# A change to a kernel

A Trainium2 kernel in raw Bass. Each change is traced through the code before it is run; then its result is given, and at the end why.

## The inputs

From the reference program:

~~~python
kernel_name = 'mk_decoder_preln_d2_seqx_r8_11ed19'
~~~

The reference program's inputs, by name, type and shape:

~~~text
x: float32 [8, 256, 128]
ctx_1024: float32 [8, 256, 128]
L0_attn_Wp: float32 [128, 384]
L0_attn_bp: float32 [384]
L0_attn_Wu: float32 [128, 128]
L0_attn_bu: float32 [128]
L0_attn_Wo: float32 [128, 128]
L0_attn_bo: float32 [128]
L0_xattn_igate_kernel: float32 [384, 4]
L0_xattn_igate_bias: float32 [4]
L0_xattn_fgate_kernel: float32 [384, 4]
L0_xattn_fgate_bias: float32 [4]
L0_xattn_rms_scale: float32 [32]
L0_ffn_waff: float32 [8, 128]
L0_ffn_W1: float32 [8, 128, 512]
L0_ffn_b1: float32 [8, 512]
L0_ffn_W2: float32 [8, 512, 128]
L0_ffn_b2: float32 [8, 128]
L0_ffn_affinity_threshold: float32 []
L1_attn_Wg: float32 [128, 128]
L1_attn_bg: float32 [128]
L1_attn_Wv: float32 [128, 128]
L1_attn_bv: float32 [128]
L1_attn_Wd: float32 [128, 128]
L1_attn_bd: float32 [128]
L1_xattn_wq: float32 [128, 128]
L1_xattn_wk: float32 [128, 128]
L1_xattn_wv: float32 [128, 128]
L1_xattn_wo: float32 [128, 128]
L1_ffn_w12: float32 [8, 512, 128]
L1_ffn_w3: float32 [8, 128, 256]
L1_ffn_gate_w: float32 [8, 128]
~~~

## The kernel

This version passes the check below. Parts that the changes do not touch are left out, as marked.

~~~python
import itertools
from contextlib import ExitStack
import numpy as np
import concourse.bass as bass
from concourse import mybir
F32 = mybir.dt.float32
BF16 = mybir.dt.bfloat16
I32 = mybir.dt.int32
ALU = mybir.AluOpType
ACT = mybir.ActivationFunctionType
AX = mybir.AxisListType
B, S, D = 8, 256, 128
P = 128
T = B * S // P
C = 4
CT = T // C
CW = CT * P
BC = CW // S
NH = 4
HD = D // NH
R = B * NH
E = 8
FK = 4
GH = 2
NA = 16
AD = 8
NP = B * NA
# ... lines 28 to 31 left out
OG = P // OW
SETS = -(-NP // 3)
# ... lines 34 to 39 left out
C_SLOTS = T + E - 1
C_GROUPS = -(-C_SLOTS // CT)
# ... lines 42 to 54 stand in the diff
                        ("gq", 8), ("gk", 8), ("gv", 8), ("gbias", 1), ("thr", 1), ("rms", HD), ("bo", D),
                        ("waffT", E), ("gateT", E), ("b2", D), ("prio", E), ("one_row", 1), ("half", 2)):
        COLS[name] = (at, width)
        at += width
    return at
# ... lines 60 to 67 stand in the diff
        def sb(name, shape, dt=F32):
            return es.enter_context(nc.sbuf_tensor(name, shape, dt))
# ... lines 70 to 76 stand in the diff
        ctxT = sb("ctxT", [P, T * P])
        ones = sb("ones", [P, P])
# ... lines 79 to 95 left out
        offset = sb("offset", [P, T])
        power = sb("power", [P, 2])
        scan_room = sb("scan_room", [P, 5, 2 * CW])
        gate, tnh, decay, drive, state = (scan_room[:, i, :].rearrange("p (n c) -> p n c", n=2) for i in range(5))
        zpad = sb("zpad", [P, 2, 68 * B])
        gkv = sb("gkv", [P, 8])
        sel_room = sb("sel_room", [P, R * P])
# ... lines 103 to 126 left out
        w_room = sb("w_room", [P, 2 * E * FK * P])
        w1 = w_room[:, 0:E * FK * P].rearrange("p (e f) -> p e f", e=E)
        w2 = w_room[:, E * FK * P:].rearrange("p (e k d) -> p e k d", e=E, k=FK)
        h_room = sb("h_room", [P, 2 * FK * CW])
# ... lines 131 to 142 left out
        rden = sb("rden", [P, T, E])
        aff = sb("aff", [P, T, E])
        amax = sb("amax", [P, T])
        eq = sb("eq", [P, T, E])
        pri = sb("pri", [P, T, E])
        pm = sb("pm", [P, T])
        oh = sb("oh", [P, T, E])
# ... lines 150 to 159 left out
        disp = sb("disp", [P, T, E])
        ndisp = sb("ndisp", [P, T, E])
        sums = scan_room[:, 4, :]
        size = sb("size", [P, E])
        tiles_of = sb("tiles_of", [P, E])
        tile_end = sb("tile_end", [P, E])
        shift = sb("shift", [P, E])
        row_of = sb("row_of", [P, T])
        position = sb("position", [P, E])
        gap = sb("gap", [P, E])
        to_row = sb("to_row", [P, T], I32)
        from_row = sb("from_row", [P, T], I32)
        passed = sums[:, 4 * E * T:4 * E * T + MAX_SLOTS * E].rearrange("p (n e) -> p n e", e=E)
        expert_f = sb("expert_f", [P, MAX_SLOTS])
# ... lines 174 to 179 stand in the diff
        G0 = scan_room[:, 2, :].rearrange("p (e d) -> p e d", d=D)
        b1_now = scan_room[:, 1, 0:2 * FK].rearrange("p (n k) -> p n k", n=2)
# ... lines 182 to 190 left out
        OT = sb("OT", [P, 2, 2 * P])
# ... lines 192 to 204 stand in the diff
        f_p = sb("f_p", [P, T])
        KT = w_room[:].rearrange("p (m s) -> p m s", s=S)
        QT = [room.rearrange("p (m s) -> p m s", s=S) for room in (h_room[:], sel_room[:])]
# ... lines 208 to 214 stand in the diff
            return psum[:, first * 512:(first + n) * 512].rearrange("p (r c) -> p r c", c=512)
        v_d = nc.dram_tensor("v_rows", (B, 2, P, D), F32, kind="Internal").ap()
# ... lines 217 to 224 stand in the diff
            a, w = COLS[name]
            return small[:, a:a + w]
        def cst(name):
            a, w = CONST[name]
            return const[:, a:a + w]
        ident = cst("ident")
# ... lines 231 to 300 left out
        c_totals = sem("c_totals")
# ... lines 302 to 308 stand in the diff
        c_h = sem("c_h")
# ... lines 310 to 316 stand in the diff
        d_xn = sem("d_xn")
# ... lines 318 to 330 left out
        e_turn = sem("e_turn")
# ... lines 332 to 334 left out
        e_j = sem("e_j")
# ... lines 336 to 338 left out
        e_read = sem("e_read")
# ... lines 340 to 345 left out
        f_zero = sem("f_zero")
        f_top = sem("f_top")
        f_d = sem("f_d")
# ... lines 349 to 355 stand in the diff
        f_mul = sem("f_mul")
        f_y = sem("f_y")
        f_yc = sem("f_yc")
# ... lines 359 to 392 left out
        def batch_at(step, offset):
            for b in range(B):
                if step == last_set(NA // OG * (b + 1) - 1) + offset:
                    return b
            return None
# ... lines 398 to 414 stand in the diff
                    return h, step - behind - start
            return None
        def turn_at(step):
            for h, start in enumerate(SLOT_START):
                g, left = divmod(step - start + 3, CT)
                if step == start - 1:
                    return h, 0
                if left == 0 and 0 < g < F_GROUPS[h]:
                    return h, g
            return None
        def group_tiles(h, g):
            return g * CT, min((g + 1) * CT, F_SLOTS[h])
        ACT_LOADS = (1, 3, 5, 7)
        def region_tile(tile):
# ... lines 429 to 452 stand in the diff
        by_dve = ("t", "group", "y", "gate", "route")
        def fill_bank(f):
            return ps[6 + f % 2]
        def read_count(f):
            mine = fills[f][0] in by_dve
            return sum((kind in by_dve) == mine for kind, _ in fills[:f + 1])
        def wait_read(eng, f):
            eng.wait_ge(e_read if fills[f][0] in by_dve else e_turned, read_count(f))
        block = es.enter_context(nc.Block())
        @block.sync
        def _(sp):
# ... lines 464 to 474 left out
            sp.dma_start(sel_room[0:3 * R, 0:R * P // 2], sel_in).then_inc(s_sel, 16)
# ... lines 476 to 479 left out
            sp.dma_start(w2, w2_in).then_inc(s_w2, 16)
# ... lines 481 to 494 stand in the diff
                if n not in ACT_LOADS:
                    tile = sp.value_load(tile_of[0:1, n:n + 1], min_val=0, max_val=E * T - 1)
                    sp.dma_start(xg[:, n, :], region_tile(tile)).then_inc(slot_load[n // CT], 16)
# ... lines 498 to 500 left out
            for g in range(C_GROUPS):
                t0, t1 = group_rows(g)
                sp.wait_ge(c_yc, t1)
                sp.dma_start(y_d[t0 * P:t1 * P].rearrange("(t p) d -> p t d", p=P),
                             yg[:, g % C, 0:(t1 - t0) * P].rearrange("p (t d) -> p t d", d=D)).then_inc(slot_stored[g], 16)
            sp.wait_ge(d_add, C)
            sp.dma_start(w12, w12_in).then_inc(s_w12, 16)
# ... lines 508 to 522 stand in the diff
# ... lines 523 to 525 left out
# ... lines 526 to 539 stand in the diff
                sp.dma_start(rows[:, c * CT:(c + 1) * CT, :], X[:, c * CT:(c + 1) * CT, :]).then_inc(s_out, 16)
            sp.wait_ge(s_out, 16 * C)
        @block.gpsimd
        def _(pool):
            pool.memset(ones[:], 1.0)
# ... lines 545 to 551 stand in the diff
            pool.memset(vaug[:, :, :, HD:HD + 1], 1.0).then_inc(pool_const, 1)
            ln_count = [0]
            def rstd_of(c):
                ln_count[0] += 1
                pool.wait_ge(var_ready, ln_count[0])
                t0, t1 = c * CT, (c + 1) * CT
                pool.tensor_tensor(rstd[:, t0:t1], vareps[:, t0:t1], power[:, 0:1].to_broadcast([P, CT]), ALU.pow).then_inc(rstd_ready, 1)
# ... lines 559 to 616 left out
            def fetch_tokens(c, which):
                for t in which:
                    t += c * CT
                    pool.indirect_dma_start(out=XN[:, t, :], out_offset=None, in_=y_d,
                                            in_offset=bass.IndirectOffsetOnAxis(ap=from_row[:, t:t + 1], axis=0)).then_inc(token_back[c], 16)
            fetch_tokens(0, range(CT))
            for c in range(C):
# ... lines 624 to 629 left out
                if c + 1 < C:
# ... lines 631 to 636 stand in the diff
# ... lines 637 to 641 left out
# ... lines 642 to 664 stand in the diff
            ln_count = [0]
            def copy_xnt(layer):
                def one(c):
                    n = ln_count[0]
                    act.wait_ge(xnt_turned, n + 1)
                    act.activation(XNT[layer % 2][:, c * CW:(c + 1) * CW], ps[n % 2][:], ACT.Copy).then_inc(xnt_ready, 1)
# ... lines 671 to 831 left out
            for step in range(LAST):
# ... lines 833 to 859 left out
                if turn is not None:
                    f = fill_of["slots", turn]
                    n = FIRST_GROUP[turn[0]] + turn[1]
                    t0, t1 = group_tiles(*turn)
                    w = (t1 - t0) * P
                    act.wait_ge(e_turn, f + 1)
                    if n == 0:
                        act.wait_ge(e_j, SETS)
                    if n >= 2:
# ... lines 869 to 879 stand in the diff
                    act.wait_ge(f_h, n + 1)
                    if n >= 2:
# ... lines 882 to 887 stand in the diff
# ... lines 888 to 1056 left out
                pe.matmul(in_tile, cst("earlier"), chosen, start=True, stop=True)
# ... lines 1058 to 1246 left out
            def next_fill(kind, which):
                f = fill_of[kind, which]
                if f >= 2:
                    wait_read(pe, f - 2)
                return f
            for step in range(LAST):
# ... lines 1253 to 1303 left out
                if c is not None:
# ... lines 1305 to 1308 left out
                    last.then_inc(e_turn, 1)
                c = chunk_at(step, AT_GATE)
                if c is not None:
                    f = next_fill("gate", c)
                    wait_read(pe, fill_of["norm", c])
                    for i in range(CT):
# ... lines 1315 to 1337 stand in the diff
                slot = slots_at(step)
                if slot is not None:
                    h, m = slot
                    n = FIRST_SLOT[h] + m
                    wait_read(pe, fill_of["slots", (h, m // CT)])
                    pe.wait_ge(f_w, n + 1)
                    if n == 0:
                        pe.wait_ge(e_max, SETS)
# ... lines 1346 to 1351 left out
                slot = slots_at(step, 1)
# ... lines 1353 to 1368 stand in the diff
        def _(dve):
            chain = [0]
            ln_count = [0]
            def link(ins):
                chain[0] += 1
                ins.then_inc(dve_seq, 1)
                dve.wait_ge(dve_seq, chain[0])
# ... lines 1376 to 1481 left out
            dve.tensor_copy(position[:], cst("region"))
# ... lines 1483 to 1501 left out
            def first_max(dst, scores, best, tiles=slice(0, T)):
                n = tiles.stop - tiles.start
                link(dve.tensor_tensor(eq[:, tiles], scores[:, tiles], best[:, tiles].unsqueeze(2).to_broadcast([P, n, E]), ALU.is_equal))
                link(dve.tensor_tensor(pri[:, tiles], eq[:, tiles], col("prio").unsqueeze(1).to_broadcast([P, n, E]), ALU.mult))
                link(dve.tensor_reduce(pm[:, tiles], pri[:, tiles], AX.X, ALU.max))
                return dve.tensor_tensor(dst[:, tiles], pri[:, tiles], pm[:, tiles].unsqueeze(2).to_broadcast([P, n, E]), ALU.is_equal)
            def chunk_tiles(c):
                return slice(c * CT, (c + 1) * CT)
# ... lines 1510 to 1525 left out
            def places_room():
                total, running, over, place = (sums[:, k * E * T:k * E * T + E * CT] for k in range(4))
                total, running, over = (a.rearrange("p (e t) -> p e t", e=E) for a in (total, running, over))
                return total, running, over, place.rearrange("p (t e) -> p t e", e=E)
# ... lines 1530 to 1598 left out
# ... lines 1599 to 1621 stand in the diff
                link(dve.tensor_reduce(expert_f[:, 0:n], passed[:, 0:n], AX.X, ALU.add))
                link(dve.tensor_scalar(expert_f[:, 0:n], expert_f[:, 0:n], float(E - 1), None, ALU.min))
                return dve.tensor_copy(dst, expert_f[:, 0:n])
            over = sums[:, 2 * E * T:3 * E * T].rearrange("p (e t) -> p e t", e=E)
            link(dve.tensor_tensor(size[:], position[:], cst("region"), ALU.subtract))
            link(dve.tensor_tensor(over, size[:].unsqueeze(2).to_broadcast([P, E, T]),
                                   cst("tile_sizes").unsqueeze(1).to_broadcast([P, E, T]), ALU.is_gt))
# ... lines 1629 to 1635 left out
            link(dve.tensor_tensor(expert_f[:, 0:C_SLOTS], expert_f[:, 0:C_SLOTS], cst("slot")[:, 0:C_SLOTS], ALU.add))
# ... lines 1637 to 1647 left out
                dve.scalar_tensor_tensor(out=cj[:, 0, lo], in0=row[:, lo], scalar=own, in1=cst("before")[:, m:m + S][:, lo],
                                         op0=ALU.is_ge, op1=ALU.mult, accum_out=cnt[:, 0, t:t + 1])
                dve.scalar_tensor_tensor(out=cj[:, 1, hi], in0=row[:, hi], scalar=own, in1=cst("after")[:, m:m + S][:, hi],
                                         op0=ALU.is_gt, op1=ALU.mult, accum_out=cnt[:, 1, t:t + 1]).then_inc(c_cnt, 1)
# ... lines 1652 to 1677 left out
            link(dve.scalar_tensor_tensor(out=shift[:], in0=shift[:], scalar=float(P), in1=cst("region"), op0=ALU.mult, op1=ALU.subtract))
# ... lines 1679 to 1760 left out
# ... lines 1761 to 1799 stand in the diff
                    dve.wait_ge(e_i, SETS)
                if n >= 2:
                    dve.wait_ge(f_h, n - 1)
                dve.tensor_copy(w12_now[:, n % 2, :], w12[:, bass.ds(e, 1), :].rearrange("p a f -> p (a f)")).then_inc(f_w, 1)
            def best_of(u):
                n0, n = 3 * u, len(problems_of(u))
                at = n0 % (RING * OG)
                return n, first_max_of[:].rearrange("p (x w) -> p x w", w=OW)[:, at:at + n, :]
            for step in range(LAST):
# ... lines 1809 to 1858 left out
                if c is not None:
# ... lines 1860 to 1872 stand in the diff
                            f_weights(SLOT_START.index(start), m)
                slot = slots_at(step)
                if slot is not None:
# ... lines 1876 to 1878 left out
                    if n >= 2:
                        dve.wait_ge(f_y, n - 1)
                    dve.tensor_tensor(f_hS[:, n % 2, GH:, :], ps[n % 2][:, GH * P:].rearrange("p (k c) -> p k c", k=GH),
# ... lines 1882 to 1902 stand in the diff
def _constants():
    c = np.zeros((P, NCONST), np.float32)
    i = np.arange(P)
    c[:, 0:P] = np.eye(P, dtype=np.float32)
# ... lines 1907 to 1913 stand in the diff
    for h in range(2):
        before = (s[None, :] < (h * P + i)[:, None]).astype(np.float32)
# ... lines 1916 to 1941 left out
        put(name, np.concatenate([gi[n], gf[n]], axis=1))
# ... lines 1943 to 1952 left out
    rows = np.arange(3 * R)[:, None, None] % R
# ... lines 1954 to 1982 left out
~~~

## The check

Each version is built for the chip and then run in the instruction-level simulator with its race detector on. The run must end, and the outputs must be finite and agree with the reference within bounds. A version can fail by a data race, a semaphore race, a deadlock, NaN or inf, wrong values, a read of memory that it has not written, or a refusal by the build. The simulator fills memory that was never written with NaN and refuses most reads of bytes that still belong to an earlier tile.

## Change 1, to the kernel above

~~~diff
--- before.py
+++ after.py
@@ -42,13 +42,16 @@
 REGION = T * P
 RANKS_FIRST, RANKS_BETWEEN = 5, 3
 TOP = 2
-PARTS = (range(0, T - 2 * CT), range(T - 2 * CT, T - CT), range(T - CT, T))
 SLOT_DELAY = 2
-F_SLOTS = [TOP * len(part) + E - 1 for part in PARTS]
+FULL = [max(0, TOP * CT * (c + 1) - (E - 1)) for c in range(1, C - 1)]
+F_SLOTS = [FULL[0], FULL[1] - FULL[0], TOP * T + E - 1 - FULL[1]]
+PHASES = len(F_SLOTS)
 F_GROUPS = [-(-n // CT) for n in F_SLOTS]
-FIRST_SLOT = [sum(F_SLOTS[:p]) for p in range(len(PARTS) + 1)]
-FIRST_GROUP = [sum(F_GROUPS[:p]) for p in range(len(PARTS) + 1)]
+FIRST_SLOT = [sum(F_SLOTS[:p]) for p in range(PHASES + 1)]
+FIRST_GROUP = [sum(F_GROUPS[:p]) for p in range(PHASES + 1)]
 MAX_SLOTS = max([C_SLOTS] + F_SLOTS)
+SLOTS_2 = sum(F_SLOTS)
+CARRY = D + 2
 def _pack_columns():
     at = 0
     for name, width in (("bw", 1), ("bk", 1), ("bu", 1), ("bg", 1), ("bv", 1), ("bd", 1), ("b1", E * FK),
@@ -60,8 +63,9 @@
 NCOLS = _pack_columns()
 CONST = {"ident": (0, P), "neg_ji": (P, P), "neg_ij": (2 * P, P), "before": (3 * P, 2 * S), "after": (3 * P + 2 * S, 2 * S),
          "earlier": (3 * P + 4 * S, P), "tile_sizes": (4 * P + 4 * S, T),
-         "slot": (4 * P + 4 * S + T, MAX_SLOTS), "region": (4 * P + 4 * S + T + MAX_SLOTS, E)}
-NCONST = CONST["region"][0] + E
+         "slot": (4 * P + 4 * S + T, MAX_SLOTS), "region": (4 * P + 4 * S + T + MAX_SLOTS, E),
+         "token": (4 * P + 4 * S + T + MAX_SLOTS + E, T), "spare": (4 * P + 4 * S + 2 * T + MAX_SLOTS + E, SLOTS_2)}
+NCONST = CONST["spare"][0] + SLOTS_2
 def build(nc, x, ctx_in, ctxT_in, small_in, const_in, wp_in, wu_in, wo_in, w1_in, w2_in, lw_in, aw_in, sel_in, w12_in, w3_in, out):
     es = ExitStack()
     with es:
@@ -70,7 +74,8 @@
         def sem(name):
             return es.enter_context(nc.semaphore(name))
         X = sb("X", [P, T, D])
-        XN = sb("XN", [P, T, D])
+        XN_room = sb("XN", [P, T, CARRY])
+        XN = XN_room[:, :, 0:D]
         XNT = [sb(f"XNT{i}", [P, T * P]) for i in range(2)]
         small = sb("small", [P, NCOLS])
         const = sb("const", [P, NCONST])
@@ -174,6 +179,11 @@
         expert_of = sb("expert_of", [P, C_SLOTS], I32)
         tile_of = sb("tile_of", [P, C_SLOTS], I32)
         f_expert_of = sb("f_expert_of", [P, FIRST_SLOT[-1]], I32)
+        f_tile_of = sb("f_tile_of", [P, SLOTS_2], I32)
+        f_prio = sb("f_prio", [P, SLOTS_2])
+        f_dest_f = sb("f_dest_f", [P, CT])
+        f_dest_row = sb("f_dest_row", [P, SLOTS_2], I32)
+        done = sb("done", [P, E])
         f_row = sb("f_row", [P, T])
         f_rows = sb("f_rows", [P, TOP, T], I32)
         w1_now = scan_room[:, 0, :].rearrange("p (n f) -> p n f", n=2)
@@ -192,13 +202,13 @@
         w12 = scan_room[:, 0:4, :].rearrange("p a (n c) -> p (a n) c", n=2)
         w3 = ctxT[:].rearrange("p (e k d) -> p e k d", e=E, k=GH)
         f_p2 = sb("f_p2", [P, T])
-        f_xg = [XNT[1][:].rearrange("p (t d) -> p t d", d=P), h_room[:, T * P:].rearrange("p (t d) -> p t d", d=P),
-                w_room[:, 0:2 * T * P].rearrange("p (t d) -> p t d", d=P)]
+        f_xg = [room.rearrange("p (t d) -> p t d", d=CARRY)
+                for room in (XNT[1][:, 0:F_SLOTS[0] * CARRY], h_room[:, T * P:T * P + F_SLOTS[1] * CARRY], w_room[:, 0:F_SLOTS[2] * CARRY])]
         f_hS = h_room[:, 8 * P:8 * P + 4 * GH * P].rearrange("p (n k c) -> p n k c", n=2, k=2 * GH)
         f_xgT = sel_room[:, 0:2 * CW].rearrange("p (n c) -> p n c", n=2)
         w12_now = sel_room[:, 2 * CW:4 * CW].rearrange("p (n f) -> p n f", n=2)
-        f_yg = sel_room[:, 4 * CW:8 * CW].rearrange("p (n c) -> p n c", n=4)
-        f_back_rows = w_room[:, E * FK * P:].rearrange("p (j t d) -> p j t d", j=TOP, d=P)
+        f_yg = sel_room[:, 4 * CW:8 * CW].rearrange("p (n d) -> p n d", d=D)
+        f_back_rows = w_room[:, E * FK * P:].rearrange("p (t j d) -> p t j d", j=TOP, d=D)
         f_m2 = sb("f_m2", [P, T])
         f_z = sb("f_z", [P, T])
         f_e = sb("f_e", [P, T])
@@ -208,7 +218,6 @@
         QM = sb("QM", [P, AHEAD, S])
         Va = v_room[:, 0:2 * NP * (AD + 1)].rearrange("p (n d) -> p n d", d=AD + 1)
         OV = sb("OV", [P, 2, S])
-        zero_row = OV[:, 0, 0:P]
         psum = es.enter_context(nc.psum_tensor("bank", [P, 8 * 512], F32))
         ps = [psum[:, i * 512:(i + 1) * 512] for i in range(8)]
         def banks(first, n):
@@ -217,8 +226,8 @@
         o_d = nc.dram_tensor("o_rows", (T, P, D), F32, kind="Internal").ap()
         xg_d = nc.dram_tensor("slot_rows", (E * REGION, D), F32, kind="Internal").ap()
         y_d = nc.dram_tensor("slot_outputs", (C_SLOTS * P, D), F32, kind="Internal").ap()
-        f_xg_d = [nc.dram_tensor(f"part_rows{h}", (F_SLOTS[h] * P, D), F32, kind="Internal").ap() for h in range(len(PARTS))]
-        f_y_d = [nc.dram_tensor(f"part_outputs{h}", (F_SLOTS[h] * P, D), F32, kind="Internal").ap() for h in range(len(PARTS))]
+        f_xg_d = nc.dram_tensor("expert_rows", (E * REGION, CARRY), F32, kind="Internal").ap()
+        f_y_d = nc.dram_tensor("token_outputs", (SLOTS_2 * P + TOP * T * P, D), F32, kind="Internal").ap()
         def problems(rows):
             return rows.rearrange("i p (g d) -> (i p g) d", d=AD).rearrange("(n p) d -> p n d", p=P)
         def col(name):
@@ -302,7 +311,7 @@
         c_rows = sem("c_rows")
         c_expert = sem("c_expert")
         c_sent = sem("c_sent")
-        slot_load = [sem(f"slot_load{g}") for g in range(max([C_GROUPS] + F_GROUPS))]
+        slot_load = [sem(f"slot_load{g}") for g in range(C_GROUPS)]
         c_xt = sem("c_xt")
         c_xtc = sem("c_xtc")
         c_w = sem("c_w")
@@ -310,7 +319,7 @@
         c_act = sem("c_act")
         c_y = sem("c_y")
         c_yc = sem("c_yc")
-        slot_stored = [sem(f"slot_stored{g}") for g in range(max([C_GROUPS] + F_GROUPS))]
+        slot_stored = [sem(f"slot_stored{g}") for g in range(C_GROUPS)]
         token_back = [sem(f"token_back{c}") for c in range(C)]
         c_acc = sem("c_acc")
         d_proj = sem("d_proj")
@@ -349,7 +358,11 @@
         f_ex = sem("f_ex")
         f_sorted = sem("f_sorted")
         f_expert = sem("f_expert")
-        f_sent = [sem(f"f_sent{h}") for h in range(len(PARTS))]
+        f_sent = [sem(f"f_sent{c}") for c in range(C)]
+        f_load = slot_load + [sem(f"f_load{n}") for n in range(C_GROUPS, FIRST_GROUP[-1])]
+        f_dest = sem("f_dest")
+        f_out = token_back + [sem("f_out")]
+        f_back = slot_stored
         f_w = sem("f_w")
         f_h = sem("f_h")
         f_silu = sem("f_silu")
@@ -398,17 +411,14 @@
         AT_T, AT_J, AT_PV, AT_GROUP = 2, 5, 6, 7
         AT_OUT, AT_Y = 13, 14
         AT_STATS, AT_NORM, AT_XT, AT_GATE = AT_Y + 1, AT_Y + 2, AT_Y + 3, AT_Y + 4
-        AT_TOP, AT_PLACE, AT_SEND = AT_Y + 5, AT_Y + 6, AT_Y + 7
-        SLOT_START = [SETS + AT_PV + SLOT_DELAY + FIRST_SLOT[h] + h for h in range(len(PARTS))]
-        LAST = SLOT_START[-1] + F_SLOTS[-1] + 1
+        AT_TOP, AT_PLACE, AT_SEND, AT_TABLE = AT_Y + 5, AT_Y + 6, AT_Y + 7, AT_Y + 7
+        OUT_BEHIND, HALF = 6, T // 2
+        SLOT_START = [SETS + AT_PV + SLOT_DELAY + FIRST_SLOT[h] + h for h in range(PHASES)]
+        LATE_CHUNK = 2
+        LAST = SLOT_START[-1] + F_SLOTS[-1] + OUT_BEHIND
         def chunk_at(step, offset):
             b = batch_at(step, offset)
             return b // BC if b is not None and b % BC == BC - 1 else None
-        def part_at(step, offset):
-            for h, part in enumerate(PARTS):
-                if batch_at(step, offset) == part.stop * P // S - 1:
-                    return h
-            return None
         def slots_at(step, behind=0):
             for h, start in enumerate(SLOT_START):
                 if 0 <= step - behind - start < F_SLOTS[h]:
@@ -429,24 +439,28 @@
             return xg_d.rearrange("(t p) d -> p t d", p=P)[:, bass.ds(tile, 1), :].rearrange("p t d -> p (t d)")
         def c_group_size(g):
             return min(CT, C_SLOTS - g * CT)
-        def loads_of(h, g):
-            return 1 + sum(g < n for n in F_GROUPS[:h]) + (c_group_size(g) if g < C_GROUPS else 0)
-        def stores_of(h, g):
-            return 1 + sum(g < n for n in F_GROUPS[:h]) + (g < C_GROUPS)
         def part_and_group(n):
-            h = max(h for h in range(len(PARTS)) if FIRST_GROUP[h] <= n)
+            h = max(h for h in range(PHASES) if FIRST_GROUP[h] <= n)
             return h, n - FIRST_GROUP[h]
         def slot_rows_of(h, g):
             t0, t1 = group_tiles(h, g)
-            if h > 0:
-                t0, t1 = t0 + FIRST_SLOT[h] - F_SLOTS[0], t1 + FIRST_SLOT[h] - F_SLOTS[0]
-                return f_xg[2][:, t0:t1, :]
-            return f_xg[0][:, t0:t1, :] if t0 < T else f_xg[1][:, t0 - T:t1 - T, :]
+            return f_xg[h][:, t0:t1, :]
+        def loads_of(h, g):
+            n = FIRST_GROUP[h] + g
+            t0, t1 = group_tiles(h, g)
+            return (c_group_size(n) if n < C_GROUPS else 0) + t1 - t0
+        def outs_of(k):
+            return (CT if k < C else 0) + min(HALF, SLOTS_2 - k * HALF)
+        def expert_tile(tile):
+            return f_xg_d.rearrange("(t p) d -> p t d", p=P)[:, bass.ds(tile, 1), :].rearrange("p t d -> p (t d)")
+        def outputs_of(c):
+            first = SLOTS_2 * P + TOP * c * CT * P
+            return f_y_d[first:first + TOP * CT * P].rearrange("(t p j) d -> p t j d", p=P, j=TOP)
         fills = []
         for step in range(LAST):
             for kind, which in (("t", slot_at(step, AT_T)), ("pv", slot_at(step, AT_PV)), ("group", slot_at(step, AT_GROUP)),
                                 ("out", batch_at(step, AT_OUT)), ("y", batch_at(step, AT_Y)), ("norm", chunk_at(step, AT_XT)),
-                                ("gate", chunk_at(step, AT_GATE)), ("route", part_at(step, AT_PLACE)), ("slots", turn_at(step))):
+                                ("gate", chunk_at(step, AT_GATE)), ("route", chunk_at(step, AT_PLACE)), ("slots", turn_at(step))):
                 if which is not None:
                     fills.append((kind, which))
         fill_of = {f: n for n, f in enumerate(fills)}
@@ -481,14 +495,14 @@
             sp.wait_ge(pool_const, 1)
             sp.dma_start(xg_d.rearrange("(p k m) d -> p k (m d)", p=P, m=AHEAD * S // D),
                          QM[:].rearrange("p a s -> p (a s)").unsqueeze(1).to_broadcast([P, E * REGION * D // (P * AHEAD * S), AHEAD * S])).then_inc(c_zero, 16)
-            for h in range(len(PARTS)):
-                sp.dma_start(f_xg_d[h].rearrange("(t p) d -> p t d", p=P), zero_row.unsqueeze(1).to_broadcast([P, F_SLOTS[h], P])).then_inc(f_zero, 16)
             sp.dma_start(lw[:], lw_in).then_inc(s_lw, 16)
             def group_rows(g):
                 return g * CT, min((g + 1) * CT, C_SLOTS)
             for b in range(B):
                 sp.wait_ge(e_kvc, b + 1)
                 sp.dma_start(v_d[b].rearrange("i p d -> p i d"), v_tm[:, b]).then_inc(e_kvd, 16)
+            sp.dma_start(f_xg_d.rearrange("(p k m) d -> p k (m d)", p=P, m=4),
+                         QM[:].rearrange("p a s -> p (a s)")[:, 0:4 * CARRY].unsqueeze(1).to_broadcast([P, E * REGION // (4 * P), 4 * CARRY])).then_inc(f_zero, 16)
             sp.wait_ge(c_sent, 16 * T)
             sp.wait_ge(c_expert, 1)
             for n in range(C_SLOTS):
@@ -508,15 +522,14 @@
             sp.wait_ge(e_kt, 4 * C)
             sp.dma_start(w3, w3_in).then_inc(s_w3, 16)
             def load_slots(h):
-                sp.wait_ge(f_sent[h], 16 * TOP * len(PARTS[h]))
-                if h == 0:
-                    sp.wait_ge(e_j, SETS // 2 + 1)
-                else:
-                    sp.wait_ge(e_j, SETS)
-                    sp.wait_ge(e_turn, fill_of["slots", (h - 1, F_GROUPS[h - 1] - 1)] + 1)
-                for g in range(F_GROUPS[h]):
-                    t0, t1 = group_tiles(h, g)
-                    sp.dma_start(slot_rows_of(h, g), f_xg_d[h][t0 * P:t1 * P].rearrange("(t p) d -> p t d", p=P)).then_inc(slot_load[g], 16)
+                for c in range(C)[(0 if h == 0 else h + 1):h + 2]:
+                    sp.wait_ge(f_sent[c], 16 * TOP * CT)
+                sp.wait_ge(f_expert, h + 1)
+                sp.wait_ge(e_j, SETS // 2 + 1 if h < 2 else SETS)
+                for m in range(F_SLOTS[h]):
+                    n = FIRST_SLOT[h] + m
+                    tile = sp.value_load(f_tile_of[0:1, n:n + 1], min_val=0, max_val=E * T - 1)
+                    sp.dma_start(f_xg[h][:, m, :], expert_tile(tile)).then_inc(f_load[FIRST_GROUP[h] + m // CT], 16)
             for b in range(B):
                 if b == B - 1:
                     load_slots(0)
@@ -526,14 +539,12 @@
                 if b >= 2:
                     sp.wait_ge(e_turn, fill_of["out", b - 2] + 1)
                 sp.dma_start(Otm[:, b % 2], o_d[2 * b:2 * b + 2].rearrange("i p d -> p i d")).then_inc(e_ot[b % 2], 16)
-            for n in range(FIRST_GROUP[-1]):
-                if n + 2 in FIRST_GROUP[1:-1]:
-                    load_slots(FIRST_GROUP.index(n + 2))
-                h, g = part_and_group(n)
-                t0, t1 = group_tiles(h, g)
-                sp.wait_ge(f_yc, n + 1)
-                sp.dma_start(f_y_d[h][t0 * P:t1 * P].rearrange("(t p) d -> p t d", p=P),
-                             f_yg[:, n % 4, 0:(t1 - t0) * P].rearrange("p (t d) -> p t d", d=D)).then_inc(slot_stored[g], 16)
+            for h in range(1, PHASES):
+                load_slots(h)
+            for k in range(len(f_out)):
+                sp.wait_ge(f_out[k], 16 * outs_of(k))
+            for c in range(0, C, 2):
+                sp.dma_start(f_back_rows[:, c * CT:(c + 1) * CT], outputs_of(c)).then_inc(f_back[c], 16)
             rows = out.rearrange("(t p) d -> p t d", p=P)
             for c in range(C):
                 sp.wait_ge(f_acc, c + 1)
@@ -545,7 +556,6 @@
             pool.memset(power[:, 0:1], -0.5)
             pool.memset(power[:, 1:2], 0.5).then_inc(pool_seq, 1)
             pool.memset(zpad[:], 0.0)
-            pool.memset(zero_row, 0.0)
             pool.memset(QM[:], 0.0)
             pool.memset(first_max_of[:], 0.0)
             pool.memset(v_room[:, T * NH * (HD + 1):T * NH * (HD + 1) + HW], 0.0)
@@ -631,6 +641,15 @@
                     fetch_tokens(c + 1, range(CT - 1, CT))
             for c in range(C):
                 rstd_of(c)
+            def send_twice(c, i):
+                t = c * CT + i
+                if c == 0 and i == 0:
+                    pool.wait_ge(f_zero, 16)
+                if i == 0:
+                    pool.wait_ge(f_sorted, c + 1)
+                for j in range(TOP):
+                    pool.indirect_dma_start(out=f_xg_d, out_offset=bass.IndirectOffsetOnAxis(ap=f_rows[:, j, t:t + 1], axis=0),
+                                            in_=XN_room[:, t, :], in_offset=None).then_inc(f_sent[c], 16)
             for step in range(LAST):
                 v = set_at(step, AT_J)
                 if v is not None:
@@ -642,23 +661,22 @@
                 c = chunk_at(step, AT_STATS)
                 if c is not None:
                     rstd_of(c)
-                for i in range(T):
-                    h = part_at(step, AT_SEND + i)
-                    if h is not None and i < len(PARTS[h]):
-                        if i == 0:
-                            pool.wait_ge(f_zero, 16 * len(PARTS))
-                            pool.wait_ge(f_sorted, h + 1)
-                        t = PARTS[h].start + i
-                        for j in range(TOP):
-                            pool.indirect_dma_start(out=f_xg_d[h], out_offset=bass.IndirectOffsetOnAxis(ap=f_rows[:, j, t:t + 1], axis=0),
-                                                    in_=XN[:, t, :], in_offset=None).then_inc(f_sent[h], 16)
-            for h, part in enumerate(PARTS):
-                for g in range(F_GROUPS[h]):
-                    pool.wait_ge(slot_stored[g], 16 * stores_of(h, g))
-                for t in part:
-                    for j in range(TOP):
-                        pool.indirect_dma_start(out=f_back_rows[:, j, t, :], out_offset=None, in_=f_y_d[h],
-                                                in_offset=bass.IndirectOffsetOnAxis(ap=f_rows[:, j, t:t + 1], axis=0)).then_inc(token_back[t // CT], 16)
+                for i in range(CT):
+                    c = chunk_at(step, AT_SEND + i)
+                    if c is not None and c < LATE_CHUNK:
+                        send_twice(c, i)
+                c = chunk_at(step, AT_SEND)
+                if c is not None and c >= LATE_CHUNK:
+                    for i in range(CT):
+                        send_twice(c, i)
+                slot = slots_at(step, OUT_BEHIND)
+                if slot is not None:
+                    h, m = slot
+                    n = FIRST_SLOT[h] + m
+                    pool.wait_ge(f_dest, FIRST_GROUP[h] + m // CT + 1)
+                    pool.wait_ge(f_yc, n + 1)
+                    pool.indirect_dma_start(out=f_y_d, out_offset=bass.IndirectOffsetOnAxis(ap=f_dest_row[:, n:n + 1], axis=0),
+                                            in_=f_yg[:, n % T, :], in_offset=None).then_inc(f_out[n // HALF], 16)
         @block.scalar
         def _(act):
             act.dma_start(small[:], small_in).then_inc(s_small, 16)
@@ -869,11 +887,6 @@
                         h, g = part_and_group(n - 2)
                         act.wait_ge(f_h, FIRST_SLOT[h] + group_tiles(h, g)[1])
                     act.activation(f_xgT[:, n % 2, 0:w], fill_bank(f)[:, 0:w], ACT.Copy).then_inc(e_turned, 1)
-                h = part_at(step, AT_TOP)
-                if h is not None:
-                    part = slice(PARTS[h].start, PARTS[h].stop)
-                    act.wait_ge(f_d, h + 1)
-                    act.activation(f_e[:, part], f_z[:, part], ACT.Exp).then_inc(f_ex, 1)
                 slot = slots_at(step)
                 if slot is not None:
                     n = FIRST_SLOT[slot[0]] + slot[1]
@@ -882,6 +895,19 @@
                         act.wait_ge(f_mul, n - 1)
                     act.activation(f_hS[:, n % 2, 0:GH, :], ps[n % 2][:, 0:GH * P].rearrange("p (k c) -> p k c", k=GH),
                                    ACT.Silu).then_inc(f_silu, 1)
+                slot = slots_at(step, 1)
+                if slot is not None:
+                    n = FIRST_SLOT[slot[0]] + slot[1]
+                    act.wait_ge(f_y, n + 1)
+                    if n >= T and n % HALF == 0:
+                        act.wait_ge(f_out[(n - T) // HALF], 16 * outs_of((n - T) // HALF))
+                    act.activation(f_yg[:, n % T, :], ps[3 + n % 2][:, 0:D], ACT.Copy).then_inc(f_yc, 1)
+            act.wait_ge(f_d, C)
+            act.activation(f_e[:], f_z[:], ACT.Exp).then_inc(f_ex, 1)
+            for k in range(len(f_out)):
+                act.wait_ge(f_out[k], 16 * outs_of(k))
+            for c in range(1, C, 2):
+                act.dma_start(f_back_rows[:, c * CT:(c + 1) * CT], outputs_of(c)).then_inc(f_back[c], 16)
         @block.tensor
         def _(pe):
             ln_count = [0]
@@ -1315,23 +1341,22 @@
                         t = c * CT + i
                         last = pe.matmul(fill_bank(f)[:, i * E:(i + 1) * E], XNT[0][:, t * P:(t + 1) * P], col("gateT"), start=True, stop=True)
                     last.then_inc(e_turn, 1)
-                h = part_at(step, AT_PLACE)
-                if h is not None:
-                    f = next_fill("route", h)
-                    pe.wait_ge(f_top, h + 1)
-                    width = len(PARTS[h]) * E
-                    sent = disp[:, PARTS[h].start:PARTS[h].stop, :].rearrange("p t e -> p (t e)")
-                    pe.matmul(fill_bank(f)[:, 0:width], cst("earlier"), sent, start=True, stop=True)
-                    pe.matmul(fill_bank(f)[:, width:2 * width], ones[:], sent, start=True, stop=True).then_inc(e_turn, 1)
+                c = chunk_at(step, AT_PLACE)
+                if c is not None:
+                    f = next_fill("route", c)
+                    pe.wait_ge(f_top, c + 1)
+                    sent = disp[:, c * CT:(c + 1) * CT, :].rearrange("p t e -> p (t e)")
+                    pe.matmul(fill_bank(f)[:, 0:CT * E], cst("earlier"), sent, start=True, stop=True)
+                    pe.matmul(fill_bank(f)[:, CT * E:2 * CT * E], ones[:], sent, start=True, stop=True).then_inc(e_turn, 1)
                 turn = turn_at(step)
                 if turn is not None:
                     f = next_fill("slots", turn)
                     h, g = turn
-                    pe.wait_ge(slot_load[g], 16 * loads_of(h, g))
+                    pe.wait_ge(f_load[FIRST_GROUP[h] + g], 16 * loads_of(h, g))
                     rows = slot_rows_of(h, g)
                     t0, t1 = group_tiles(h, g)
                     for i in range(t1 - t0):
-                        last = pe.transpose(fill_bank(f)[:, i * P:(i + 1) * P], rows[:, i, :], ident)
+                        last = pe.transpose(fill_bank(f)[:, i * P:(i + 1) * P], rows[:, i, 0:D], ident)
                     last.then_inc(e_turn, 1)
                 if u is not None and u >= 2:
                     first_pass(u)
@@ -1353,16 +1378,15 @@
                 if slot is not None:
                     h, m = slot
                     n = FIRST_SLOT[h] + m
-                    group = FIRST_GROUP[h] + m // CT
                     e = pe.value_load(f_expert_of[0:1, n:n + 1], min_val=0, max_val=E - 1)
                     pe.wait_ge(f_mul, n + 1)
                     if n == 0:
                         pe.wait_ge(s_w3, 16)
                         pe.wait_ge(e_p, SETS)
-                    if m % CT == 0 and group >= 2:
-                        pe.wait_ge(f_yc, group - 1)
+                    if n >= 2:
+                        pe.wait_ge(f_yc, n - 1)
                     for k in range(GH):
-                        last = pe.matmul(ps[3 + group % 2][:, (m % CT) * P:(m % CT + 1) * P], f_hS[:, n % 2, GH + k, :], w3[:, bass.ds(e, 1), k, :],
+                        last = pe.matmul(ps[3 + n % 2][:, 0:D], f_hS[:, n % 2, GH + k, :], w3[:, bass.ds(e, 1), k, :],
                                          start=(k == 0), stop=(k == GH - 1))
                     last.then_inc(f_y, 1)
         @block.vector
@@ -1599,23 +1623,6 @@
             choose(C - 1)
             running_places(C - 1)
             region_rows(C - 1)
-            def slot_places(n, in_tile, in_all):
-                total, running, over, place = (sums[:, k * E * T:k * E * T + E * n] for k in range(4))
-                total, running, over = (a.rearrange("p (e t) -> p e t", e=E) for a in (total, running, over))
-                place = place.rearrange("p (t e) -> p t e", e=E)
-                link(dve.tensor_copy(total, in_all.rearrange("p (t e) -> p e t", e=E)))
-                link(dve.tensor_tensor_scan(running.rearrange("p e t -> p (e t)"), ones[:, 0:E * n], total.rearrange("p e t -> p (e t)"),
-                                            0.0, ALU.mult, ALU.add))
-                link(dve.tensor_tensor(running, running, total, ALU.subtract))
-                link(dve.tensor_reduce(size[:], total, AX.X, ALU.add))
-                link(dve.tensor_tensor(over, size[:].unsqueeze(2).to_broadcast([P, E, n]),
-                                       cst("tile_sizes")[:, 0:n].unsqueeze(1).to_broadcast([P, E, n]), ALU.is_gt))
-                link(dve.tensor_reduce(tiles_of[:], over, AX.X, ALU.add))
-                link(dve.tensor_tensor_scan(tile_end[:], ones[:, 0:E], tiles_of[:], 0.0, ALU.mult, ALU.add))
-                link(dve.tensor_tensor(shift[:], tile_end[:], tiles_of[:], ALU.subtract))
-                link(dve.scalar_tensor_tensor(out=shift[:], in0=shift[:], scalar=float(P), in1=running[:, :, 0], op0=ALU.mult, op1=ALU.subtract))
-                link(dve.tensor_tensor(place, in_tile.rearrange("p (t e) -> p t e", e=E), running.rearrange("p e t -> p t e"), ALU.add))
-                return place, dve.tensor_tensor(place, place, shift[:].unsqueeze(1).to_broadcast([P, n, E]), ALU.add)
             def slot_experts(n, dst):
                 link(dve.tensor_tensor(passed[:, 0:n], tile_end[:].unsqueeze(1).to_broadcast([P, n, E]),
                                        cst("slot")[:, 0:n].unsqueeze(2).to_broadcast([P, n, E]), ALU.is_le))
@@ -1761,39 +1768,85 @@
             d_norm(4, 2)
             d_norm(4, 3)
             ln_count[0] = 5 * C
-            def best_two(h):
-                part = slice(PARTS[h].start, PARTS[h].stop)
-                link(dve.tensor_reduce(amax[:, part], aff[:, part], AX.X, ALU.max))
-                link(first_max(oh, aff, amax, part))
-                link(dve.scalar_tensor_tensor(out=rden[:, part], in0=oh[:, part], scalar=-3.0e38, in1=aff[:, part], op0=ALU.mult, op1=ALU.add))
-                link(dve.tensor_reduce(f_m2[:, part], rden[:, part], AX.X, ALU.max))
-                dve.tensor_tensor(f_z[:, part], f_m2[:, part], amax[:, part], ALU.subtract).then_inc(f_d, 1)
-                link(first_max(ndisp, rden, f_m2, part))
-                dve.tensor_tensor(disp[:, part], oh[:, part], ndisp[:, part], ALU.add).then_inc(f_top, 1)
-            def route(h):
-                part = slice(PARTS[h].start, PARTS[h].stop)
-                width = len(PARTS[h]) * E
-                f = fill_of["route", h]
+            def best_two(c):
+                ts = chunk_tiles(c)
+                link(dve.tensor_reduce(amax[:, ts], aff[:, ts], AX.X, ALU.max))
+                link(first_max(oh, aff, amax, ts))
+                link(dve.tensor_copy(XN_room[:, ts, D + 1], pm[:, ts]))
+                link(dve.scalar_tensor_tensor(out=rden[:, ts], in0=oh[:, ts], scalar=-3.0e38, in1=aff[:, ts], op0=ALU.mult, op1=ALU.add))
+                link(dve.tensor_reduce(f_m2[:, ts], rden[:, ts], AX.X, ALU.max))
+                dve.tensor_tensor(f_z[:, ts], f_m2[:, ts], amax[:, ts], ALU.subtract).then_inc(f_d, 1)
+                link(first_max(ndisp, rden, f_m2, ts))
+                dve.tensor_tensor(disp[:, ts], oh[:, ts], ndisp[:, ts], ALU.add).then_inc(f_top, 1)
+            def route(c):
+                ts = chunk_tiles(c)
+                f = fill_of["route", c]
+                total, running, over, place = places_room()
+                in_tile, in_all = (fill_bank(f)[:, k * CT * E:(k + 1) * CT * E].rearrange("p (t e) -> p t e", e=E) for k in range(2))
                 dve.wait_ge(e_turn, f + 1)
-                place, last = slot_places(len(PARTS[h]), fill_bank(f)[:, 0:width], fill_bank(f)[:, width:2 * width])
-                last.then_inc(e_read, 1)
+                dve.tensor_copy(place, in_tile)
+                dve.tensor_copy(total, in_all.rearrange("p t e -> p e t")).then_inc(e_read, 1)
                 dve.wait_ge(e_read, read_count(f))
+                link(dve.tensor_tensor_scan(running.rearrange("p e t -> p (e t)"), ones[:, 0:E * CT], total.rearrange("p e t -> p (e t)"),
+                                            0.0, ALU.mult, ALU.add))
+                link(dve.tensor_tensor(running, running, total, ALU.subtract))
+                link(dve.tensor_tensor(shift[:], position[:], running[:, :, 0], ALU.subtract))
+                link(dve.tensor_reduce(size[:], total, AX.X, ALU.add))
+                link(dve.tensor_tensor(place, place, running.rearrange("p e t -> p t e"), ALU.add))
+                link(dve.tensor_tensor(place, place, shift[:].unsqueeze(1).to_broadcast([P, CT, E]), ALU.add))
                 for j, pick in enumerate((oh, ndisp)):
-                    link(dve.tensor_tensor(eq[:, part], place, pick[:, part], ALU.mult))
-                    link(dve.tensor_reduce(f_row[:, part], eq[:, part], AX.X, ALU.add))
-                    last = dve.tensor_copy(f_rows[:, j, part], f_row[:, part])
+                    link(dve.tensor_tensor(eq[:, ts], place, pick[:, ts], ALU.mult))
+                    link(dve.tensor_reduce(f_row[:, ts], eq[:, ts], AX.X, ALU.add))
+                    last = dve.tensor_copy(f_rows[:, j, ts], f_row[:, ts])
                     if j == 0:
                         link(last)
                 last.then_inc(f_sorted, 1)
-                slot_experts(F_SLOTS[h], f_expert_of[:, FIRST_SLOT[h]:FIRST_SLOT[h + 1]]).then_inc(f_expert, 1)
-                dve.wait_ge(f_ex, h + 1)
-                link(dve.tensor_scalar(f_p[:, part], f_e[:, part], 1.0, None, ALU.add))
-                link(dve.reciprocal(f_m2[:, part], f_p[:, part]))
-                link(dve.tensor_tensor(f_p2[:, part], f_e[:, part], f_m2[:, part], ALU.mult))
+                link(dve.tensor_tensor(position[:], position[:], size[:], ALU.add))
+            def slot_list(h):
+                n, mine = F_SLOTS[h], slice(FIRST_SLOT[h], FIRST_SLOT[h + 1])
+                over = sums[:, 2 * E * T:3 * E * T].rearrange("p (e t) -> p e t", e=E)
+                full_only = float(P - 1) if h < PHASES - 1 else 0.0
+                link(dve.scalar_tensor_tensor(out=size[:], in0=position[:], scalar=-full_only, in1=cst("region"), op0=ALU.add, op1=ALU.subtract))
+                link(dve.tensor_tensor(over, size[:].unsqueeze(2).to_broadcast([P, E, T]),
+                                       cst("tile_sizes").unsqueeze(1).to_broadcast([P, E, T]), ALU.is_gt))
+                link(dve.tensor_reduce(tiles_of[:], over, AX.X, ALU.add))
+                dve.tensor_scalar(gap[:], tiles_of[:], -1.0, float(T), ALU.mult, ALU.add)
+                link(dve.tensor_tensor(shift[:], tiles_of[:], done[:], ALU.subtract))
+                link(dve.tensor_tensor_scan(tile_end[:], ones[:, 0:E], shift[:], 0.0, ALU.mult, ALU.add))
+                link(slot_experts(n, f_expert_of[:, mine]))
+                link(dve.tensor_scalar(f_prio[:, mine], expert_f[:, 0:n], -1.0, float(E), ALU.mult, ALU.add))
+            def slot_tiles(h):
+                n, mine = F_SLOTS[h], slice(FIRST_SLOT[h], FIRST_SLOT[h + 1])
+                crossed = passed[:, 0:n, 0:E - 1]
+                link(dve.tensor_tensor(gap[:, 0:E - 1], gap[:, 0:E - 1], done[:, 1:E], ALU.add))
+                link(dve.tensor_tensor(crossed, crossed, gap[:, 0:E - 1].unsqueeze(1).to_broadcast([P, n, E - 1]), ALU.mult))
+                link(dve.tensor_reduce(expert_f[:, 0:n], crossed, AX.X, ALU.add))
+                link(dve.scalar_tensor_tensor(out=expert_f[:, 0:n], in0=expert_f[:, 0:n], scalar=done[:, 0:1], in1=cst("slot")[:, 0:n],
+                                              op0=ALU.add, op1=ALU.add))
+                link(dve.tensor_scalar(expert_f[:, 0:n], expert_f[:, 0:n], float(E * T - 1), None, ALU.min))
+                dve.tensor_copy(f_tile_of[:, mine], expert_f[:, 0:n]).then_inc(f_expert, 1)
+                dve.wait_ge(f_expert, h + 1)
+                if h < PHASES - 1:
+                    link(dve.tensor_tensor(size[:], tile_end[:], shift[:], ALU.subtract))
+                    link(dve.tensor_scalar(size[:], size[:], -1.0, float(n), ALU.mult, ALU.add))
+                    link(dve.scalar_tensor_tensor(out=size[:], in0=size[:], scalar=0.0, in1=shift[:], op0=ALU.max, op1=ALU.min))
+                    link(dve.tensor_tensor(done[:], done[:], size[:], ALU.add))
+            def destinations(h, g):
+                t0, t1 = group_tiles(h, g)
+                rows = slot_rows_of(h, g)
+                n0, n1 = FIRST_SLOT[h] + t0, FIRST_SLOT[h] + t1
+                dve.wait_ge(f_load[FIRST_GROUP[h] + g], 16 * loads_of(h, g))
+                dest = f_dest_f[:, 0:t1 - t0]
+                link(dve.tensor_tensor(dest, rows[:, :, D + 1], f_prio[:, n0:n1], ALU.is_equal))
+                link(dve.tensor_tensor(dest, rows[:, :, D], dest, ALU.subtract))
+                link(dve.tensor_tensor(dest, dest, cst("spare")[:, n0:n1], ALU.max))
+                dve.tensor_copy(f_dest_row[:, n0:n1], dest).then_inc(f_dest, 1)
+                dve.wait_ge(f_dest, FIRST_GROUP[h] + g + 1)
+            link(dve.tensor_copy(XN_room[:, :, D], cst("token")))
+            link(dve.tensor_copy(position[:], cst("region")))
+            link(dve.tensor_tensor(done[:], position[:], cst("region"), ALU.subtract))
             def f_weights(h, m):
                 n = FIRST_SLOT[h] + m
-                if m == 0:
-                    dve.wait_ge(f_expert, h + 1)
                 e = dve.value_load(f_expert_of[0:1, n:n + 1], min_val=0, max_val=E - 1)
                 if n == 0:
                     dve.wait_ge(s_w12, 16)
@@ -1860,13 +1913,19 @@
                     f = fill_of["gate", c]
                     dve.wait_ge(e_turn, f + 1)
                     dve.tensor_copy(aff[:, c * CT:(c + 1) * CT], fill_bank(f)[:, 0:CT * E].rearrange("p (t e) -> p t e", e=E)).then_inc(e_read, 1)
-                h = part_at(step, AT_TOP)
-                if h is not None:
-                    dve.wait_ge(e_read, read_count(fill_of["gate", PARTS[h].stop // CT - 1]))
-                    best_two(h)
-                h = part_at(step, AT_PLACE)
-                if h is not None:
-                    route(h)
+                c = chunk_at(step, AT_TOP)
+                if c is not None:
+                    dve.wait_ge(e_read, read_count(fill_of["gate", c]))
+                    best_two(c)
+                c = chunk_at(step, AT_PLACE)
+                if c is not None:
+                    route(c)
+                c = chunk_at(step, AT_TABLE)
+                if c is not None and c >= 1:
+                    slot_list(c - 1)
+                c = chunk_at(step, AT_TABLE + 1)
+                if c is not None and c >= 1:
+                    slot_tiles(c - 1)
                 for start in SLOT_START:
                     if step == start - 1:
                         for m in range(2):
@@ -1882,21 +1941,17 @@
                                       f_hS[:, n % 2, 0:GH, :], ALU.mult).then_inc(f_mul, 1)
                     if m + 2 < F_SLOTS[h]:
                         f_weights(h, m + 2)
-                slot = slots_at(step, 1)
-                if slot is not None and (slot[1] % CT == CT - 1 or slot[1] == F_SLOTS[slot[0]] - 1):
-                    h, m = slot
-                    group = FIRST_GROUP[h] + m // CT
-                    w = (m % CT + 1) * P
-                    dve.wait_ge(f_y, FIRST_SLOT[h] + m + 1)
-                    if group >= 4:
-                        h, g = part_and_group(group - 4)
-                        dve.wait_ge(slot_stored[g], 16 * stores_of(h, g))
-                    dve.tensor_copy(f_yg[:, group % 4, 0:w], ps[3 + group % 2][:, 0:w]).then_inc(f_yc, 1)
+                if slot is not None and slot[1] % CT == 0:
+                    destinations(slot[0], slot[1] // CT)
+            dve.wait_ge(f_ex, 1)
+            link(dve.tensor_scalar(f_p[:], f_e[:], 1.0, None, ALU.add))
+            link(dve.reciprocal(f_m2[:], f_p[:]))
+            link(dve.tensor_tensor(f_p2[:], f_e[:], f_m2[:], ALU.mult))
             for c in range(C):
-                dve.wait_ge(token_back[c], 16 * CT + 16 * TOP * CT)
+                dve.wait_ge(f_back[c], 16 * 2)
                 for j, weight in enumerate((f_m2, f_p2)):
                     for t in range(c * CT, (c + 1) * CT):
-                        last = dve.scalar_tensor_tensor(out=X[:, t, :], in0=f_back_rows[:, j, t, :], scalar=weight[:, t:t + 1],
+                        last = dve.scalar_tensor_tensor(out=X[:, t, :], in0=f_back_rows[:, t, j, :], scalar=weight[:, t:t + 1],
                                                         in1=X[:, t, :], op0=ALU.mult, op1=ALU.add)
                     last.then_inc((f_first, f_acc)[j], 1)
                     dve.wait_ge((f_first, f_acc)[j], c + 1)
@@ -1907,7 +1962,9 @@
     c[:, P:2 * P] = np.where(i[:, None] > i[None, :], NEG, 0.0)
     c[:, 2 * P:3 * P] = np.where(i[None, :] > i[:, None], NEG, 0.0)
     for name, values in (("earlier", i[:, None] < i[None, :]), ("tile_sizes", P * np.arange(T)[None, :]),
-                         ("slot", np.arange(MAX_SLOTS)[None, :]), ("region", REGION * np.arange(E)[None, :])):
+                         ("slot", np.arange(MAX_SLOTS)[None, :]), ("region", REGION * np.arange(E)[None, :]),
+                         ("token", SLOTS_2 * P + 1 + TOP * (P * np.arange(T)[None, :] + i[:, None])),
+                         ("spare", P * np.arange(SLOTS_2)[None, :] + i[:, None])):
         at, width = CONST[name]
         c[:, at:at + width] = values
     s = np.arange(S)
~~~

### Trace

1. Hunks in order.
- Constants: `PARTS` goes; FULL=[9,17], `F_SLOTS`=[9,8,22], `FIRST_SLOT`=[0,9,17,39], `F_GROUPS`=[3,2,6], `FIRST_GROUP`=[0,3,5,11], `SLOTS_2`=39, `CARRY`=130; `MAX_SLOTS` stays 23.
- `CONST`: new "token" and "spare".
- `XN_room` has two extra columns; `f_tile_of`, `f_prio`, `f_dest_f`, `f_dest_row`, `done` are new.
- `f_xg`, `f_yg`, `f_back_rows` get new shapes; `zero_row` goes.
- DRAM: one `f_xg_d` of 16384x130, one `f_y_d` of 9088x128.
- Semaphores: `f_sent` per chunk, `f_load`, `f_dest`, `f_out`, `f_back`.
- Schedule helpers and fills: route per chunk.
- SP: zero DMA moved and read from `QM`; per-tile loads; final output loads.
- Pool: `send_twice`, per-slot scatter.
- ACT: y copy moved here, Exp after the loop, odd output loads.
- PE: route, turn and y bank by slot.
- DVE: `route`, `slot_list`, `slot_tiles`, `destinations`, tail.
- `_constants`: token and spare values.

2. Room layouts. `h_room` has 4096 columns: `f_hS` takes 1024..2048 and `f_xg[1]` 2048..3088 (8*130=1040). `f_xg[0]` takes 1170 of 2048 in `XNT[1]`. `w_room` has 8192: `f_xg[2]` takes 0..2860, `f_back_rows` 4096..8192. `f_yg` is 2048 columns, 16 slots of 128. Nothing overlaps. `load_slots(2)` waits `e_j` for `SETS` before writing over `KT`; phases 0 and 1 wait for the 22 that in the old phase 0 covered `XNT[1]` and `h_room`. SBUF growth is under 1 KiB net and the total cannot be formed.

3. Placement. `position` starts at `region`. In `route`, `running` is an exclusive scan over (e t); subtracting `running[:, :, 0]` through `shift` leaves position + tiles before + tokens before. Then `position += size`. Chunk rows are disjoint. The two PSUM copies precede the wait on `e_read`, whose increment sits on the second copy on the same FIFO engine.

4. Are there always enough full tiles? After chunk 1 there are 1024 tokens * 2 = 16 tiles' worth over 8 experts, so at least 16-7=9 full ones; after chunk 2, 17. `size = position-127-region`, `> 128k`: a count of 127 gives 0, 128 gives 1, 255 gives 1, 256 gives 2. Correct. The last phase subtracts 0 and gets ceilings, at most 39-17=22. No pad occurs in phases 0 and 1.

5. Tile numbers. For expert e: slot + done[0] + sum over e'<e of (16 - tiles[e'] + done[e'+1]) = 16e + done[e] + slot - tile_end[e-1]. Correct. `done` then grows by min(max(n - before, 0), shift). `passed` lies at 512..696 of `sums`, clear of `places_room`. Could a `route` overwrite `shift` between `slot_list` and `slot_tiles`? They are one step apart, while chunks are about ten steps apart (128 problems in sets of 3, 4 chunks), so no.

6. Destinations. A first choice has D+1 column equal to `f_prio` = 8 - expert, so 4992+1+2*token - 1; a second choice keeps the 1. A zero row gives 0, and max with `spare` gives n*128+p, unique and under 4992. The largest is 4993+2*2047=9087, inside 9088. The values of `prio` are set in lines left out; `first_max` needs them descending and positive, which suits 8-e. `outputs_of` uses (t p j), matching 2*token+j, and weight 0 is `f_m2` = 1/(1+e).

7. Counts. `f_load` has 6+5=11 entries; `loads_of` for n=5 is 3 old loads plus 4 new ones (phase 2, group 0). `f_out` has 5: token_back needs 16*(4+8), the last 16*7. `slot_stored` wait of 32 is one store plus one load. Old increments were awaited in the earlier stage before these begin.

8. Ring `f_yg`. ACT writes slot 16 at step 62+7+1=70 and waits `f_out[0]`, slots 0..7; Pool sends slot 7 at 52+7+6=65. Slot 24 at step 79 needs slot 15, sent at 74. Slot 32 at 87 needs slot 23, sent at 83. The last scatter is at 71+21+6=98, and `LAST` is 99. No cycle.

9. PSUM y. PE slot n writes `ps[3 + n % 2]` after `f_yc` reaches n-1, so slot n-2 has been copied; ACT copies after `f_y` n+1. One engine per bank at a time. First use keeps `e_p` at `SETS`.

10. SP order. `load_slots(0)` stands before batch 7's `Otm`. It needs `f_sent[0..1]`, about step 46 on Pool, and `f_expert` 1, about step 44 on DVE. Batch 7's output is not needed until about step 55, so no circle. Phase 1 needs about step 53 and is first consumed at 60; phase 2 needs about step 64 and is first consumed at 69.

11. Loads against later sends into `f_xg_d`. Phase 0 loads may overlap chunk 2's scatter, which waits only `f_sorted`. Do they touch the same rows? Listed tiles are full from chunks 0 and 1, and later rows start at the advanced `position`, so bytes are disjoint. Phase 2 takes the partial tiles only after `f_sent[3]`.

12. The zero DMA. It now reads `QM[...][:, 0:4 * CARRY]`, 520 columns; AHEAD is left out, though 520 fits for AHEAD of 3 or more. `QM` was cleared before `pool_const`. Pool waits `f_zero` only at chunk 0's send, about step 31, while attention may refill `QM` earlier. Does something order that? Writers of `QM` are left out. In the printed lines SP puts `c_sent`, the slot loads and stores behind this DMA, and the attention layer follows that whole stage; yet the Trainium skill says that completion is not FIFO per issuing engine, and that a later DMA on one engine says nothing about an earlier one's other engines. The old `zero_row` in `OV` had the same shape of dependence without a visible earlier wait. This stays a possible race, unproven.

13. `XN_room` columns D and D+1. `link(dve.tensor_copy(XN_room[:, :, D], cst("token")))` precedes the step loop; `pm` is copied before `ndisp` replaces it, and `f_sorted` follows both, so Pool reads written bytes. They are disjoint from `XN`'s 128 columns.

14. Removed waits. `f_weights` lost its `f_expert` wait, but `slot_experts` is linked on DVE. PE and ACT reach the table values behind `f_w`. ACT's Exp waits `f_d` C=4, and the DVE tail waits `f_ex` 1. Both output loads wait all five `f_out`.

15. Weighing: placement, lists, destinations, counts and rings agree. The riskiest new access is the `QM` read by the zero DMA, whose later writers are not printed; the partial overlap of loads and sends closes on disjoint rows through `link(dve.tensor_tensor(position[:], position[:], size[:], ALU.add))`. No certain failure follows, so the forecast is a pass, with a data race as the chief alternative.

Verdict before the run: it passes the check (chance of passing: 73 in 100).

### Result

The version passed the check. It also gave the right result on a Trainium2 chip.

## Why change 1 passed

A near version failed with a semaphore race:

~~~text
SemaphoreRace: Activation (I-2724) waits for semaphore $247 f_out >= 112, which can be met by Pool (I-1532) (incremented it to 112) and also by Pool (I-1607) (incremented it to 352): on hardware the wait may pass after either.
~~~

From that version to this one (the hunks that bear on the fault; one other is left out):

~~~diff
--- before.py
+++ after.py
@@ -362,5 +362,5 @@
         f_load = slot_load + [sem(f"f_load{n}") for n in range(C_GROUPS, FIRST_GROUP[-1])]
         f_dest = sem("f_dest")
-        f_out = sem("f_out")
+        f_out = token_back + [sem("f_out")]
         f_back = slot_stored
         f_w = sem("f_w")
@@ -413,5 +413,5 @@
         AT_STATS, AT_NORM, AT_XT, AT_GATE = AT_Y + 1, AT_Y + 2, AT_Y + 3, AT_Y + 4
         AT_TOP, AT_PLACE, AT_SEND, AT_TABLE = AT_Y + 5, AT_Y + 6, AT_Y + 7, AT_Y + 7
-        OUT_BEHIND = 6
+        OUT_BEHIND, HALF = 6, T // 2
         SLOT_START = [SETS + AT_PV + SLOT_DELAY + FIRST_SLOT[h] + h for h in range(PHASES)]
         LATE_CHUNK = 2
@@ -450,4 +450,6 @@
             t0, t1 = group_tiles(h, g)
             return (c_group_size(n) if n < C_GROUPS else 0) + t1 - t0
+        def outs_of(k):
+            return (CT if k < C else 0) + min(HALF, SLOTS_2 - k * HALF)
         def expert_tile(tile):
             return f_xg_d.rearrange("(t p) d -> p t d", p=P)[:, bass.ds(tile, 1), :].rearrange("p t d -> p (t d)")
@@ -674,5 +677,5 @@
                     pool.wait_ge(f_yc, n + 1)
                     pool.indirect_dma_start(out=f_y_d, out_offset=bass.IndirectOffsetOnAxis(ap=f_dest_row[:, n:n + 1], axis=0),
-                                            in_=f_yg[:, n % T, :], in_offset=None).then_inc(f_out, 16)
+                                            in_=f_yg[:, n % T, :], in_offset=None).then_inc(f_out[n // HALF], 16)
         @block.scalar
         def _(act):
@@ -897,10 +900,11 @@
                     n = FIRST_SLOT[slot[0]] + slot[1]
                     act.wait_ge(f_y, n + 1)
-                    if n >= T:
-                        act.wait_ge(f_out, 16 * (n - T + 1))
+                    if n >= T and n % HALF == 0:
+                        act.wait_ge(f_out[(n - T) // HALF], 16 * outs_of((n - T) // HALF))
                     act.activation(f_yg[:, n % T, :], ps[3 + n % 2][:, 0:D], ACT.Copy).then_inc(f_yc, 1)
             act.wait_ge(f_d, C)
             act.activation(f_e[:], f_z[:], ACT.Exp).then_inc(f_ex, 1)
-            act.wait_ge(f_out, 16 * SLOTS_2)
+            for k in range(len(f_out)):
+                act.wait_ge(f_out[k], 16 * outs_of(k))
             for c in range(1, C, 2):
                 act.dma_start(f_back_rows[:, c * CT:(c + 1) * CT], outputs_of(c)).then_inc(f_back[c], 16)
~~~

The weak point is reuse of the 16 rows of `f_yg`: ACT overwrites row `n % T` while the scatter that reads slot n-16 may be in flight. The near version counted all 39 scatters on one `f_out` and waited `16 * (n - T + 1)`. At n = 22 that is 112. The message gives Pool's increment to 112, likely slot 6's, and another to 352 = 16*22, likely slot 21's. Slot 21's scatter waits for `f_dest` 7 and `f_yc` 22, which DVE and ACT give before the n = 22 wait, so it can already be in flight. The Trainium skill's DMA page gives the rule: DMAs finish independently, so with several in flight on one semaphore an intermediate count does not say which landed.

Here `f_out[n // HALF]` splits the scatters by eight, and ACT waits only at n = 16, 24 and 32, for `16 * outs_of((n - T) // HALF)`, the whole count: 16*(4+8) = 192, the four being the earlier gathers on `token_back`. Each of these semaphores receives exactly that total, so no subset reaches it. The group holds every slot whose row the next eight copies (seven at n = 32) replace. The chip also gave the right result; no chip run of the near version is shown.

The trace in hindsight. The forecast was right. Steps 7 and 8 decide it: the totals 16*(4+8) and 16*7, and the waits at slots 16, 24 and 32 against slots 7, 15 and 23, recount correctly. Neither says why a full count is needed where a partial one fails, and step 15 ranks the `QM` read as riskiest instead. The step numbers in step 8 are each one too high: `SETS` is 43, so `SLOT_START` is 51, 61 and 70, the last scatter is at 97 and `LAST` is 98; the order it finds is unchanged. Step 14 is false as to ACT in "PE and ACT reach the table values behind `f_w`": the printed ACT slot lines read no table; PE reads `f_expert_of`, and SP reads `f_tile_of` behind `f_expert`. Step 7's "awaited in the earlier stage", step 10's step estimates through `last_set`, and step 12's doubt about `QM` rest on left-out lines. The pass shows no race reported over `QM`, without printing its ordering line.

To carry over. When a ring buffer is freed by completions of several DMAs in flight, check that each reuse wait asks for the whole count its semaphore can have received by then, leaving out increments ordered after the ones it counts; a running partial count on one shared semaphore can be met by later transfers that are not so ordered.
